# A change to a kernel

A Trainium2 kernel in Tile for eight cores. Each change is traced through the code before it is run; then its result is given, and at the end why.

## The inputs

From the reference program:

~~~python
kernel_name = 'mk_flamingo_gated_d1_seqx_r4_4ac406'
~~~

The reference program's inputs, by name, type and shape, before any split over the cores:

~~~text
x: bfloat16 [128, 128, 256]
ctx_1024: bfloat16 [128, 128, 256]
fside_Bx16xSxS2_0: bfloat16 [128, 16, 128, 128]
g_xattn: bfloat16 [1]
g_ffn: bfloat16 [1]
L0_xattn_Wq: bfloat16 [256, 256]
L0_xattn_bq: bfloat16 [256]
L0_xattn_Aq: bfloat16 [8, 256]
L0_xattn_Bq: bfloat16 [256, 8]
L0_xattn_Wk: bfloat16 [256, 256]
L0_xattn_bk: bfloat16 [256]
L0_xattn_Ak: bfloat16 [8, 256]
L0_xattn_Bk: bfloat16 [256, 8]
L0_xattn_Wv: bfloat16 [256, 256]
L0_xattn_bv: bfloat16 [256]
L0_xattn_Av: bfloat16 [8, 256]
L0_xattn_Bv: bfloat16 [256, 8]
L0_ffn_Wg: bfloat16 [256, 8]
L0_ffn_bg: bfloat16 [8]
L0_ffn_W1: bfloat16 [8, 256, 256]
L0_ffn_b1: bfloat16 [8, 256]
L0_ffn_W2: bfloat16 [8, 256, 256]
L0_ffn_b2: bfloat16 [8, 256]
~~~

## The kernel

This version passes the check below.

~~~python
from concourse import bass, mybir, masks
from concourse.libnrt import ArmIdentity
from concourse.kernels.custom_comms.operand import get_peer_info
from contextlib import ExitStack
F32, BF16, I32, U32 = mybir.dt.float32, mybir.dt.bfloat16, mybir.dt.int32, mybir.dt.uint32
ALU = mybir.AluOpType
ACTF = mybir.ActivationFunctionType
AX = mybir.AxisListType
ET = mybir.EngineType
NB = 16
GA, GB = 8, 6
GC = NB - GA - GB
EPS = 1e-5
BIG = 1e30
LO, HI = 1e-25, 1e25
SLOT = list(range(GA)) + [GA + GC + i for i in range(GB)] + [GA + i for i in range(GC)]
NF = 16
def input_shard_spec():
    return {}
def _chip_cores(n):
    return {ArmIdentity(k, n=n).logical: ArmIdentity(k, n=n).pa for k in range(n)}
def kernel(tc, ins, outs):
    nc = tc.nc
    ins = {k: v[tuple(slice(None) for _ in v.shape)] for k, v in ins.items()}
    x, ctx, bias = ins["x"], ins["ctx_1024"], ins["fside_Bx16xSxS2_0"]
    out = outs[0]
    cores = _chip_cores(128)
    with ExitStack() as st:
        pid = nc.sync.partition_id()
        const = st.enter_context(tc.tile_pool(name="const", bufs=1))
        acts = st.enter_context(tc.tile_pool(name="acts", bufs=1))
        io = st.enter_context(tc.tile_pool(name="io", bufs=3))
        bpool = st.enter_context(tc.tile_pool(name="bpool", bufs=4))
        wk = st.enter_context(tc.tile_pool(name="wk", bufs=2))
        ppool = st.enter_context(tc.tile_pool(name="ppool", bufs=2))
        sm = st.enter_context(tc.tile_pool(name="sm", bufs=2))
        psS = st.enter_context(tc.tile_pool(name="psS", bufs=1, space=bass.MemoryType.PSUM))
        psO = st.enter_context(tc.tile_pool(name="psO", bufs=1, space=bass.MemoryType.PSUM))
        psM = st.enter_context(tc.tile_pool(name="psM", bufs=3, space=bass.MemoryType.PSUM))
        dram = st.enter_context(tc.tile_pool(name="dram", bufs=1, space=bass.MemoryType.DRAM))
        x1 = acts.tile([128, NB, 256], F32, name="x1")
        rcpall = acts.tile([128, NB, 16], F32, name="rcpall")
        OW = NB * 256 + NF
        obuf = acts.tile([128, OW], BF16, name="obuf")
        recv = acts.tile([128, 7, OW], BF16, name="recv")
        st.enter_context(tc.manual_schedule())
        def load_xc(b0, n, dyn=None):
            s = bass.ds(pid * NB + b0, n) if dyn is None else bass.ds(dyn, n)
            xg = io.tile([128, 4, 256], BF16, name="xg", bufs=4)[:, 0:n, :]
            nc.sync.dma_start(out=xg, in_=x[s].rearrange("b q c -> q b c"))
            cg = io.tile([128, 4, 256], BF16, name="cg", bufs=2)[:, 0:n, :]
            nc.sync.dma_start(out=cg, in_=ctx[s].rearrange("b q c -> q b c"))
            return xg, cg
        def load_bias(b):
            bt = bpool.tile([128, 4, 512], BF16, name="bt")
            nc.sync.dma_start(out=bt[:], in_=bias[bass.ds(pid * NB + b, 1)].rearrange("o (r h) (q j) k -> (o h q) r (j k)", r=4, j=4))
            return bt
        warm = const.tile([128, 1], F32, name="warm")
        nc.vector.memset(warm[:], 0.0)
        nc.scalar.activation(warm[:], warm[:], ACTF.Exp)
        wl = {}
        for i, n in enumerate("kqv"):
            bb = recv[:, i, 1024:1040].rearrange("p (c r) -> p c r", c=2)
            a = recv[0:8, i, 512:768]
            if n != "v":
                nc.scalar.dma_start(out=bb, in_=ins[f"L0_xattn_B{n}"].rearrange("(c o) r -> o c r", c=2))
                nc.scalar.dma_start(out=a, in_=ins[f"L0_xattn_A{n}"][:, :])
            w = recv[:, i, 0:512].rearrange("p (c h) -> p c h", c=2)
            if n == "k":
                xcs = {0: load_xc(0, 4)}
            nc.sync.dma_start(out=w, in_=ins[f"L0_xattn_W{n}"].rearrange("(c o) h -> o c h", c=2))
            wl[n] = (w, a, bb)
        for key, t in (("B", wl["v"][2]), ("A", wl["v"][1])):
            nc.sync.dma_start(out=t, in_=ins["L0_xattn_Bv"].rearrange("(c o) r -> o c r", c=2) if key == "B" else ins["L0_xattn_Av"][:, :])
        bts = {0: load_bias(0)}
        xcs[1] = load_xc(4, 4)
        bts |= {b: load_bias(b) for b in (1, 2)}
        ident = const.tile([128, 128], BF16, name="ident")
        masks.make_identity(nc, ident[:])
        stage = const.tile([128, 128], BF16, name="stage")
        nc.vector.memset(stage[:], 0.0)
        pidx = const.tile([128, 1], I32, name="pidx")
        nc.gpsimd.iota(pidx[:], pattern=[[0, 1]], base=0, channel_multiplier=1)
        for i, n in enumerate("qk"):
            nc.gpsimd.dma_start(out=stage[2 * i:2 * i + 2, :].rearrange("c (r j) -> c r j", r=4),
                                in_=ins[f"L0_xattn_b{n}"].rearrange("(r c j) -> c r j", r=4, c=2))
        nc.gpsimd.dma_start(out=stage[4:20, :], in_=ins["L0_ffn_b1"].rearrange("e (c p) -> (e c) p", c=2))
        def row(name, n, key):
            t = const.tile([128, n], BF16, name=name)
            nc.gpsimd.dma_start(out=t[:], in_=ins[key].flatten().rearrange("(o n) -> o n", o=1).broadcast_to((128, n)))
            return t
        g2 = const.tile([128, 2], BF16, name="g2")
        for i, k in enumerate(("g_xattn", "g_ffn")):
            nc.gpsimd.dma_start(out=g2[:, i:i + 1], in_=ins[k].flatten().rearrange("(o n) -> o n", o=1).broadcast_to((128, 1)))
        bvrow = row("bvrow", 256, "L0_xattn_bv")
        pmask = const.tile([128, 2], F32, name="pmask")
        nc.vector.tensor_scalar(pidx[:], pidx[:], 4, 1, ALU.logical_shift_right, ALU.bitwise_and)
        nc.vector.tensor_copy(pmask[:, 1:2], pidx[:])
        nc.vector.tensor_scalar(pmask[:, 0:1], pmask[:, 1:2], -1.0, 1.0, ALU.mult, ALU.add)
        tg = const.tile([128, 2], F32, name="tg")
        wT = {}
        lora = {}
        def lora_b(n):
            i = "kqv".index(n)
            bb = wl[n][2]
            lora[n] = recv[0:8, i, 768:1024]
            bps = psM.tile([8, 256], BF16, name="pm")
            for c in range(2):
                nc.tensor.transpose(bps[:, c * 128:(c + 1) * 128], bb[:, c, :], ident[:])
            nc.scalar.activation(lora[n], bps[:], ACTF.Copy, scale=2.0)
        def weight(n):
            w, a, _ = wl[n]
            wt = const.tile([128, 2, 256], BF16, name=f"wt{n}")
            for hc in range(2):
                ps = psM.tile([128, 256], F32, name="pm")
                for oc in range(2):
                    nc.tensor.matmul(ps[:, oc * 128:(oc + 1) * 128], lhsT=w[:, oc, hc * 128:(hc + 1) * 128], rhs=ident[:],
                                     start=oc == 0, stop=False, skip_group_check=True)
                nc.tensor.matmul(ps[:], lhsT=a[:, hc * 128:(hc + 1) * 128], rhs=lora[n], start=False, stop=True, skip_group_check=True)
                if n == "v":
                    nc.scalar.activation(wt[:, hc, :], ps[:], ACTF.Copy, scale=tg[:, 0:1])
                else:
                    nc.scalar.activation(
                        wt[:, hc, :].rearrange("p (c r j) -> p c r j", c=2, r=4),
                        ps[:].rearrange("p (r c j) -> p c r j", r=4, c=2),
                        ACTF.Copy, scale=0.25 if n == "q" else 1.0)
            wT[n] = wt
        bcols = const.tile([128, 20], F32, name="bcols")
        def bias_columns():
            stp = psM.tile([128, 128], BF16, name="pm")
            nc.tensor.transpose(stp[:], stage[:], ident[:])
            nc.vector.tensor_copy(bcols[:], stp[:, 0:20])
            for c in range(2):
                nc.vector.tensor_scalar(bqm[:, 2 * c:2 * c + 2], pmask[:], bcols[:, c:c + 1], 0.25, ALU.mult, ALU.mult)
        bqm = const.tile([128, 4], F32, name="bqm")
        bcol = {"k": bcols[:, 2:4]}
        b1c = bcols[:, 4:20]
        bvt = const.tile([128, 256], F32, name="bvt")
        vaug = acts.tile([128, 8, 16, 17], BF16, name="vaug")
        nc.gpsimd.memset(vaug[:, :, :, 16:17], 1.0)
        ntA, ntB = GA + 7, GB + 7
        nc.vector.memset(obuf[:, NB * 256:OW], 0.0)
        nc.vector.memset(recv[:, :, NB * 256:OW], 0.0)
        def ob(b):
            return obuf[:, SLOT[b] * 256:SLOT[b] * 256 + 256]
        def norm_steps(srcs, dst, tag, eng, seng=None):
            n = len(srcs)
            mv = sm.tile([128, n, 2], F32, name=f"mv{tag}")
            w = sm.tile([128, n], F32, name=f"rw{tag}")
            y = sm.tile([128, n], F32, name=f"ry{tag}")
            t = sm.tile([128, n], F32, name=f"rt{tag}")
            s6 = sm.tile([128, n, 6], F32, name=f"s6{tag}")
            stats = [lambda i=i: nc.vector.bn_stats(s6[:, i, :], srcs[i]) for i in range(n)]
            stats += [lambda i=i: nc.vector.bn_aggr(mv[:, i, :], s6[:, i, :]) for i in range(n)]
            chain = [lambda: eng.tensor_scalar(w[:], mv[:, :, 1], EPS, None, ALU.add),
                     lambda: eng.tensor_scalar(y[:].bitcast(I32), w[:].bitcast(I32), -0.5, float(0x5F3759DF), ALU.mult, ALU.add),
                     lambda: eng.tensor_scalar(w[:], w[:], -0.5, None, ALU.mult)]
            for _ in range(2):
                chain += [lambda: eng.tensor_tensor(t[:], y[:], y[:], ALU.mult),
                          lambda: eng.tensor_tensor(t[:], t[:], w[:], ALU.mult)]
                if eng is nc.vector:
                    chain += [lambda: eng.scalar_tensor_tensor(y[:], t[:], 1.5, y[:], ALU.add, ALU.mult)]
                else:
                    chain += [lambda: eng.tensor_scalar(t[:], t[:], 1.5, None, ALU.add),
                              lambda: eng.tensor_tensor(y[:], t[:], y[:], ALU.mult)]
            scale = [lambda i=i: (seng or eng).tensor_scalar(dst[:, i, :], srcs[i], mv[:, i, 0:1], y[:, i:i + 1], ALU.subtract, ALU.mult)
                     for i in range(n)]
            return stats, chain, scale
        def run(*lists):
            for fs in lists:
                for f in fs:
                    f()
        def weave(chain, other):
            res, k = [], 0
            for i, f in enumerate(chain):
                res.append(f)
                k2 = (i + 1) * len(other) // len(chain)
                res += other[k:k2]
                k = k2
            return res + other[k:]
        def project(xc, n, va, eng, tag, split=False):
            xg, cg = xc
            N = n * 128
            xn = wk.tile([128, 4, 256], BF16, name="xn")[:, 0:n, :]
            xT = wk.tile([128, 2, 512], BF16, name="xT", bufs=1)[:, :, 0:N]
            cT = wk.tile([128, 2, 512], BF16, name="cT")[:, :, 0:N]
            kT = [wk.tile([128, 512], BF16, name=f"kT{c}")[:, 0:N] for c in range(2)]
            qbd = [wk.tile([128, 2, 512], BF16, name=f"qbd{c}")[:, :, 0:N] for c in range(2)]
            norm = norm_steps([xg[:, i, :] for i in range(n)], xn, tag, eng)
            def tr(src, dst):
                pt = psM.tile([128, 2, N], BF16, name="pm")
                for kc in range(2):
                    for i in range(n):
                        nc.tensor.transpose(pt[:, kc, i * 128:(i + 1) * 128], src[:, i, kc * 128:(kc + 1) * 128], ident[:])
                nc.vector.tensor_copy(dst, pt[:])
            def k(c):
                pk = psM.tile([128, N], F32, name="pm")
                for kc in range(2):
                    nc.tensor.matmul(pk[:], lhsT=wT["k"][:, kc, c * 128:(c + 1) * 128], rhs=cT[:, kc, :], start=kc == 0, stop=kc == 1)
                nc.scalar.activation(kT[c], pk[:], ACTF.Identity, bias=bcol["k"][:, c:c + 1])
            def q(c):
                pq = psM.tile([128, N], F32, name="pm")
                for kc in range(2):
                    nc.tensor.matmul(pq[:], lhsT=wT["q"][:, kc, c * 128:(c + 1) * 128], rhs=xT[:, kc, :], start=kc == 0, stop=kc == 1)
                for par in range(2):
                    if split and par == 1:
                        nc.vector.tensor_scalar(qbd[c][:, par, :], pq[:], pmask[:, par:par + 1], bqm[:, 2 * c + par:2 * c + par + 1], ALU.mult, ALU.add)
                    else:
                        nc.scalar.activation(qbd[c][:, par, :], pq[:], ACTF.Identity, bias=bqm[:, 2 * c + par:2 * c + par + 1], scale=pmask[:, par:par + 1])
            def v(i):
                m = min(2, n - i)
                pv = psM.tile([128, m, 256], F32, name="pm")
                for u in range(m):
                    for kc in range(2):
                        nc.tensor.matmul(pv[:, u, :], lhsT=cT[:, kc, (i + u) * 128:(i + u + 1) * 128], rhs=wT["v"][:, kc, :],
                                         start=u == 0 and kc == 0, stop=u == m - 1 and kc == 1, skip_group_check=True)
                nc.vector.tensor_tensor(
                    va[:, i:i + m, :, 0:16], pv[:].rearrange("p u (h d) -> p u h d", h=16),
                    bvt[:].rearrange("p (u h d) -> p u h d", u=1, h=16).broadcast_to((128, m, 16, 16)), ALU.add)
            return dict(res=(xg, kT, qbd), norm=norm, tr=[lambda: tr(cg, cT), lambda: tr(xn, xT)],
                        k=[lambda c=c: k(c) for c in range(2)], q=[lambda c=c: q(c) for c in range(2)],
                        v=[lambda i=i: v(i) for i in range(0, n, 2)])
        def scores(b, pr):
            xg, kT, qbd = pr
            i = b % 4
            bt = bts[b]
            S2 = [psS.tile([128, 2, 512], F32, name=f"S{i}") for i in range(2)]
            S = [S2[r // 2][:, r % 2, :] for r in range(4)]
            for c in range(2):
                for r in range(4):
                    nc.tensor.matmul(S[r][:, c * 256:(c + 1) * 256],
                                     lhsT=kT[c][32 * r:32 * r + 32, i * 128:(i + 1) * 128],
                                     rhs=qbd[c][32 * r:32 * r + 32, :, i * 128:(i + 1) * 128],
                                     start=c == 0, stop=False, skip_group_check=True)
            for r in range(4):
                sv = S[r].rearrange("k (p j) -> k p j", j=4)
                for j in range(4):
                    nc.tensor.matmul(sv[:, :, j], lhsT=bt[:, r, j * 128:(j + 1) * 128], rhs=ident[:],
                                     start=False, stop=j == 3, skip_group_check=True)
            P = ppool.tile([128, 4, 512], BF16, name="P")
            for i in range(2):
                nc.scalar.activation(P[:, 2 * i:2 * i + 2, :], S2[i][:], ACTF.Exp)
            return P
        def pv(P, va, rcp, xin, x1out):
            O = psO.tile([128, 16, 17], F32, name="O")
            for h in range(16):
                nc.tensor.matmul(O[:, h, :], lhsT=P[:, h // 4, (h % 4) * 128:(h % 4 + 1) * 128], rhs=va[:, h, :],
                                 start=h == 0, stop=h == 15, skip_group_check=True)
            nc.vector.reciprocal(rcp, O[:, :, 16])
            on = sm.tile([128, 16, 16], F32, name="on")
            nc.vector.tensor_tensor(on[:], O[:, :, 0:16], rcp.unsqueeze(2).broadcast_to((128, 16, 16)), ALU.mult)
            nc.gpsimd.tensor_tensor(x1out, on[:].rearrange("p h d -> p (h d)"), xin, ALU.add)
        def pre(x1s, x2, lg, eng=nc.vector):
            n = len(x1s)
            x2T = wk.tile([128, 2, 256], BF16, name="x2T")[:, :, 0:n * 128]
            norm = norm_steps(x1s, x2, f"f{n}", eng, nc.vector)
            def tr():
                pt = psM.tile([128, 2, n * 128], BF16, name="pm")
                for i in range(n):
                    for kc in range(2):
                        nc.tensor.transpose(pt[:, kc, i * 128:(i + 1) * 128], x2[:, i, kc * 128:(kc + 1) * 128], ident[:])
                nc.vector.tensor_copy(x2T, pt[:])
            def gate():
                L = psM.tile([128, n, 8], F32, name="pm")
                for i in range(n):
                    for kc in range(2):
                        nc.tensor.matmul(L[:, i, :], lhsT=x2T[:, kc, i * 128:(i + 1) * 128], rhs=wg[:, kc, :],
                                         start=i == 0 and kc == 0, stop=i == n - 1 and kc == 1, skip_group_check=True)
                nc.vector.tensor_tensor(lg, L[:], bgrow[:].unsqueeze(1).broadcast_to((128, n, 8)), ALU.add)
            return dict(x2T=x2T, norm=norm, tr=tr, gate=gate)
        def onehot(lg, n, oh):
            bl = lambda t: t.unsqueeze(2).broadcast_to((128, n, 8))
            mx = sm.tile([128, n], F32, name=f"mx{n}")
            eq = sm.tile([128, n, 8], F32, name=f"eq{n}")
            return [lambda: nc.vector.tensor_reduce(mx[:], lg, AX.X, ALU.max),
                    lambda: nc.vector.tensor_tensor(eq[:], lg, bl(mx[:]), ALU.is_equal),
                    lambda: nc.vector.tensor_tensor(eq[:], eq[:], desc[:].unsqueeze(1).broadcast_to((128, n, 8)), ALU.mult),
                    lambda: nc.vector.tensor_reduce(mx[:], eq[:], AX.X, ALU.max),
                    lambda: nc.vector.tensor_tensor(oh, eq[:], bl(mx[:]), ALU.is_equal)]
        def dispatch(g, lg, x2, nb):
            nt = nb + 7
            bc = lambda t: t.unsqueeze(1).broadcast_to((128, nb, 8))
            oh = sm.tile([128, nb, 8], BF16, name=f"oh{g}", bufs=1)
            pos = sm.tile([128, nb], U32, name=f"pos{g}", bufs=1)
            te = sm.tile([128, nt], I32, name=f"te{g}", bufs=1)
            t8 = [sm.tile([128, 8], F32, name=f"t8{i}{g}", bufs=1) for i in range(4)]
            cnt, incl, base, zero8 = t8
            ci = sm.tile([128, 8], I32, name=f"ci{g}", bufs=1)
            ps_ = sm.tile([128, nb, 8], F32, name=f"ps_{g}", bufs=1)
            posf = sm.tile([128, nb], F32, name=f"posf{g}", bufs=1)
            tj = sm.tile([128, nt, 8], F32, name=f"tj{g}", bufs=1)
            tef = sm.tile([128, nt], F32, name=f"tef{g}", bufs=1)
            C = []
            def count():
                C.append(psM.tile([128, nb + 1, 8], F32, name="pm"))
                nc.tensor.matmul(C[0][:, 0:nb, :], lhsT=trif[:], rhs=oh[:], start=True, stop=False, skip_group_check=True)
                for i in range(nb):
                    nc.tensor.matmul(C[0][:, i + 1:nb + 1, :], lhsT=ones[:], rhs=oh[:, i:i + 1, :].broadcast_to((128, nb - i, 8)),
                                     start=False, stop=i == nb - 1, skip_group_check=True)
            v = nc.vector
            where = [lambda: v.tensor_scalar(ci[:], C[0][:, nb, :], 127.0, None, ALU.add),
                     lambda: v.memset(zero8[:], 0.0),
                     lambda: v.tensor_scalar(ci[:], ci[:], 7, 7, ALU.logical_shift_right, ALU.logical_shift_left),
                     lambda: v.tensor_copy(cnt[:], ci[:]),
                     lambda: v.tensor_tensor_scan(incl[:], cnt[:], zero8[:], 0.0, ALU.add, ALU.add),
                     lambda: v.tensor_tensor(base[:], incl[:], cnt[:], ALU.subtract),
                     lambda: v.tensor_tensor(ps_[:], C[0][:, 0:nb, :], bc(base[:]), ALU.add),
                     lambda: v.tensor_tensor(ps_[:], ps_[:], oh[:], ALU.mult),
                     lambda: v.tensor_reduce(posf[:], ps_[:], AX.X, ALU.add),
                     lambda: v.tensor_copy(pos[:], posf[:]),
                     lambda: v.tensor_tensor(tj[:], jt[:, 0:nt].unsqueeze(2).broadcast_to((128, nt, 8)),
                                             incl[:].unsqueeze(1).broadcast_to((128, nt, 8)), ALU.is_ge),
                     lambda: v.tensor_reduce(tef[:], tj[:], AX.X, ALU.add),
                     lambda: v.tensor_scalar(te[:], tef[:], 7.0, None, ALU.min)]
            sc = []
            def scatter(i):
                d = nc.gpsimd.indirect_dma_start(
                    out=xsort[:], out_offset=bass.IndirectOffsetOnAxis(ap=pos[:, i:i + 1], axis=0),
                    in_=x2[:, i, :], in_offset=None)
                for p in sc:
                    tc.declare_no_dep(d.ins, p.ins, reason="positions are unique")
                sc.append(d)
            return dict(pos=pos, te=te, hot=onehot(lg[:], nb, oh[:]), count=count, where=where,
                        scatter=[lambda i=i: scatter(i) for i in range(nb)])
        def load_sorted(nt, t0=0, t1=None):
            xs = []
            for t in range(t0, t1 or nt, 8):
                n = min(8, nt - t)
                buf = bpool.tile([128, 4, 512], BF16, name="bt")[:].rearrange("p a (b c) -> p (a b) c", c=256)
                nc.sync.dma_start(out=buf[:, 0:n, :], in_=xsort[t * 128:(t + n) * 128, :].rearrange("(t p) c -> p t c", p=128))
                xs += [buf[:, i, :] for i in range(n)]
            return xs
        def tiles(g, nt, te, xs, hooks, eng):
            es, xsTs, hTs, ybuf, phs, late = [], {}, {}, [None], [None], []
            def tr(j):
                if j % 8 == 0:
                    _, vals = nc.values_load_multi_w_load_instructions(
                        te[0:1, j:min(j + 8, nt)], engines=[ET.PE, ET.Activation, ET.DVE], min_val=0, max_val=7,
                        skip_runtime_bounds_check_because="a sum of at most 8 comparisons, clamped to 7")
                    es.extend(vals)
                pt = psM.tile([128, 2, 128], BF16, name="pm")
                for kc in range(2):
                    nc.tensor.transpose(pt[:, kc, :], xs[j][:, kc * 128:(kc + 1) * 128], ident[:])
                xsTs[j] = sm.tile([128, 2, 128], BF16, name="xsT", bufs=4)
                nc.vector.tensor_copy(xsTs[j][:], pt[:])
            def mm1(j):
                e = es[j]
                if j % 2 == 0:
                    phs[0] = psS.tile([128, 2, 512], F32, name=f"S{j // 2 % 2}")
                ph = phs[0][:, j % 2, 0:256].rearrange("p (c t) -> p c t", c=2)
                for ic in range(2):
                    for kc in range(2):
                        nc.tensor.matmul(ph[:, ic, :], lhsT=w1[:, bass.ds(e, 1), kc, ic * 128:(ic + 1) * 128].rearrange("p o i -> p (o i)"),
                                         rhs=xsTs[j][:, kc, :], start=ic == 0 and kc == 0, stop=ic == 1 and kc == 1, skip_group_check=True)
                hTs[j] = sm.tile([128, 2, 128], BF16, name="hT", bufs=3)
                for ic in range(2):
                    nc.scalar.activation(hTs[j][:, ic, :], ph[:, ic, :], ACTF.Gelu, bias=b1c[:, bass.ds(e * 2 + ic, 1)])
            def mm2(j):
                e = es[j]
                py = psM.tile([128, 256], F32, name="pm")
                for ic in range(2):
                    nc.tensor.matmul(py[:], lhsT=hTs[j][:, ic, :], rhs=w2[:, bass.ds(e, 1), ic, :].rearrange("p o i -> p (o i)"), start=ic == 0, stop=ic == 1)
                if j % 8 == 0:
                    ybuf[0] = bpool.tile([128, 4, 512], BF16, name="bt")[:].rearrange("p a (b c) -> p (a b) c", c=256)
                nc.vector.scalar_tensor_tensor(ybuf[0][:, j % 8, :], py[:], tg[:, 1:2], b2t[:, bass.ds(e * 256, 256)], ALU.mult, ALU.add)
                if j % 4 == 3 or j == nt - 1:
                    t = j // 4 * 4
                    src = ybuf[0][:, t % 8:j % 8 + 1, :]
                    late.append(lambda: eng.dma_start(out=ysort[g][t * 128:(j + 1) * 128, :].rearrange("(t p) c -> p t c", p=128), in_=src))
            for j in range(nt + 3):
                if j < nt:
                    tr(j)
                if 0 <= j - 2 < nt:
                    mm1(j - 2)
                if late:
                    late.pop()()
                if 0 <= j - 3 < nt:
                    mm2(j - 3)
                for f in hooks.get(j, ()):
                    f()
            late.pop()()
        def gather(g, b0, nb, pos):
            yts = {}
            def get(i):
                yts[i] = sm.tile([128, 256], BF16, name="yt", bufs=8)
                nc.gpsimd.indirect_dma_start(
                    out=yts[i][:], out_offset=None, in_=ysort[g][:],
                    in_offset=bass.IndirectOffsetOnAxis(ap=pos[:, i:i + 1], axis=0))
            def add(i):
                nc.vector.tensor_tensor(ob(b0 + i), x1[:, b0 + i, :], yts[i][:], ALU.add)
            return [lambda i=i: get(i) for i in range(nb)], [lambda i=i: add(i) for i in range(nb)]
        def dense(lg, x2T, n, x1s, outs_):
            N = n * 128
            hot = onehot(lg, n, ohp[:, 0:n, 0:8])
            ohT = sm.tile([128, 256], BF16, name="ohT", bufs=1)[:, 0:N]
            ohm = sm.tile([128, 256], BF16, name="ohm", bufs=1)[:, 0:N]
            pyc = []
            def prep():
                pt = psM.tile([128, N], BF16, name="pm")
                for i in range(n):
                    nc.tensor.transpose(pt[:, i * 128:(i + 1) * 128], ohp[:, i, :], ident[:])
                nc.vector.tensor_copy(ohT, pt[:])
                nc.vector.tensor_scalar(ohm, pt[:], -1.0, None, ALU.add)
            hTs, phs = {}, [None]
            def mm1(e):
                if e % 2 == 0:
                    phs[0] = psS.tile([128, 2, 512], F32, name=f"S{e // 2 % 2}")
                ph = phs[0][:, e % 2, 0:2 * N].rearrange("p (c t) -> p c t", c=2)
                for ic in range(2):
                    for kc in range(2):
                        nc.tensor.matmul(ph[:, ic, :], lhsT=w1[:, e, kc, ic * 128:(ic + 1) * 128], rhs=x2T[:, kc, :],
                                         start=ic == 0 and kc == 0, stop=False, skip_group_check=True)
                    nc.tensor.matmul(ph[:, ic, :], lhsT=bsel[:, e, :], rhs=ohm, start=False, stop=ic == 1, skip_group_check=True)
                hTs[e] = sm.tile([128, 2, 256], BF16, name="hTd", bufs=3)[:, :, 0:N]
                for ic in range(2):
                    nc.scalar.activation(hTs[e][:, ic, :], ph[:, ic, :], ACTF.Gelu, bias=b1c[:, 2 * e + ic:2 * e + ic + 1])
            def mm2(e):
                for i in range(n):
                    for ic in range(2):
                        nc.tensor.matmul(pyc[0][:, i, :], lhsT=hTs[e][:, ic, i * 128:(i + 1) * 128], rhs=w2[:, e, ic, :],
                                         start=False, stop=e == 7 and i == n - 1 and ic == 1, skip_group_check=True)
            def start():
                pyc.append(psO.tile([128, n, 256], F32, name="O"))
                for i in range(n):
                    nc.tensor.matmul(pyc[0][:, i, :], lhsT=ohT[:, i * 128:(i + 1) * 128], rhs=b2p[:], start=i == 0, stop=False, skip_group_check=True)
            def main():
                mm1(0)
                start()
                for e in range(1, 10):
                    if e < 8:
                        mm1(e)
                    if e >= 2:
                        mm2(e - 2)
            def evac():
                for i in range(n):
                    nc.vector.scalar_tensor_tensor(outs_[i], pyc[0][:, i, :], tg[:, 1:2], x1s[i], ALU.mult, ALU.add)
            return hot, prep, main, evac
        span = {"A": (0, GA, 0), "C": (GA, GA + GC, 0), "B": (GA + GC, NB, NF)}
        first = {"A": 0, "B": GA, "C": GA + GB}
        def pieces(g, cuts):
            s0, s1, f = span[g]
            e = [0] + cuts + [s1 - s0]
            return [(s0 + i, s0 + j, slice((s0 + i) * 256, (s0 + j) * 256 + (f if s0 + j == s1 else 0))) for i, j in zip(e, e[1:])]
        out_r = out[:, :, :].rearrange("(r b) q c -> q r b c", r=8)
        def ship(g, part, sems, cc, enter=False):
            s0, s1, cs = part
            b0 = first[g] + s0 - span[g][0]
            cols = slice(s0 * 256, s1 * 256)
            for arm in tc.SwitchCoreId([ET.Pool, ET.SP], n=128):
                me = arm.logical % 8
                base = arm.logical - me
                if me != 0:
                    info = get_peer_info(arm.pa, cores[base])
                    cc.remote_dma(recv[:, me - 1, cs], obuf[:, cs], remote_sem=sems[me // 4],
                                  pid=info.peer_pid, routing_id=info.peer_routing_id, dma_engine_mask=info.peer_dma_mask)
                else:
                    if enter:
                        cc.wait_entry_barrier(synchronizes=[recv[:]])
                    nc.sync.dma_start(out=out_r[:, 0, b0:b0 + s1 - s0, :], in_=obuf[:, cols].rearrange("p (b c) -> p b c", c=256))
                    for sem, r0, r1 in ((sems[0], 1, 4), (sems[1], 4, 8)):
                        total = sum(bin(get_peer_info(cores[base + r], cores[base]).peer_dma_mask).count("1") for r in range(r0, r1))
                        cc.wait_inc(sem, total, acquire=[recv[:, r0 - 1:r1 - 1, cs]])
                        for r in range(r0, r1):
                            nc.sync.dma_start(out=out_r[:, r, b0:b0 + s1 - s0, :], in_=recv[:, r - 1, cols].rearrange("p (b c) -> p b c", c=256))
        x2g = {"A": wk.tile([128, GA, 256], BF16, name="x2A", bufs=1), "B": wk.tile([128, GB, 256], BF16, name="x2B", bufs=1),
               "C": wk.tile([128, GC, 256], BF16, name="x2C", bufs=1)}
        lgg = {"A": sm.tile([128, GA, 8], F32, name="lgA", bufs=1), "B": sm.tile([128, GB, 8], F32, name="lgB", bufs=1),
               "C": sm.tile([128, GC, 8], F32, name="lgC", bufs=1)}
        def group(b):
            return "A" if b < GA else "B" if b < GA + GB else "C"
        Ps, pres, proj = {}, {}, {}
        before = {b: [] for b in range(NB + 2)}
        behind = {b: [] for b in range(NB + 2)}
        late_pool = {b: [] for b in range(NB + 2)}
        late_dve = {b: [] for b in range(NB + 2)}
        def finish_pv(b):
            pv(Ps[b], vaug[:, b % 8], rcpall[:, b, :], proj[b // 4]["res"][0][:, b % 4, :], x1[:, b, :])
        def new_pre(p, eng=nc.vector):
            g = group(p)
            i = p - first[g]
            pres[p] = pre([x1[:, p, :], x1[:, p + 1, :]], x2g[g][:, i:i + 2, :], lgg[g][:, i:i + 2, :], eng)
            return pres[p]
        def step(b):
            if b + 3 < NB:
                bts[b + 3] = load_bias(b + 3)
            if b % 4 == 0 and b + 8 < NB:
                xcs[b // 4 + 2] = load_xc(b + 8, 4)
            s, pg = b % 4, b // 4 + 1
            other, chain, head, tail = [], [], [], []
            if pg < 4:
                p = proj[pg]
                behind[b] += (p["tr"], p["k"], p["q"][0:1] + p["v"][0:1], p["q"][1:] + p["v"][1:])[s] if pg > 1 or s > 1 else (p["tr"][0:1], p["tr"][1:] + p["k"])[s]
            if s == 1 and pg + 1 < 4:
                proj[pg + 1] = project(xcs[pg + 1], 4, vaug[:, 4 * ((pg + 1) % 2):4 * ((pg + 1) % 2) + 4], nc.gpsimd, "a")
            if s in (1, 2) and pg + 1 < 4:
                n = proj[pg + 1]["norm"]
                i = s - 1
                other += n[0][2 * i:2 * i + 2] + n[0][4 + 2 * i:6 + 2 * i]
                if i == 1:
                    late_pool[b] += n[1] + n[2][0:1]
                    late_pool[b + 1] += n[2][1:]
            if b % 2 == 1 and b >= 3:
                n = new_pre(b - 3)["norm"]
                head, chain, tail = n[0], n[1], n[2]
                behind[b].append(pres[b - 3]["tr"])
                behind[b + 1].insert(0, pres[b - 3]["gate"])
            Ps[b] = scores(b, proj[b // 4]["res"])
            if b == GA + 2:
                late_dve[b] += dA["hot"]
            if b == GA + 3:
                dA["count"]()
                other = weave(dA["where"], weave(chain, other) if chain else other)
                chain = []
                late_pool[b] += dA["scatter"][0:2]
                late_pool[b + 1] += dA["scatter"][2:5]
                late_pool[b + 2] += dA["scatter"][5:]
            run(head, weave(chain, other) if chain else other, tail, before[b])
            if b > 0:
                finish_pv(b - 1)
            run(behind[b], late_dve[b], late_pool[b])
        proj[0] = p0 = project(xcs[0], 4, vaug[:, 0:4], nc.vector, "a0", True)
        lora_b("k")
        run(p0["norm"][0], p0["tr"][0:1])
        weight("k")
        bias_columns()
        lora_b("q")
        run(p0["norm"][1], p0["norm"][2])
        weight("q")
        run(p0["k"], p0["tr"][1:], p0["q"])
        lora_b("v")
        nc.scalar.activation(tg[:], g2[:], ACTF.Tanh)
        weight("v")
        nc.vector.tensor_scalar(bvt[:], bvrow[:], tg[:, 0:1], None, ALU.mult)
        run(p0["v"])
        proj[1] = project(xcs[1], 4, vaug[:, 4:8], nc.vector, "a0")
        run(*proj[1]["norm"])
        ones = const.tile([128, 128], BF16, name="ones")
        nc.gpsimd.memset(ones[:], 1.0)
        trif = const.tile([128, 128], BF16, name="trif")
        nc.gpsimd.affine_select(trif[:], ones[:], pattern=[[1, 128]], base=0, channel_multiplier=-1,
                                compare_op=ALU.is_gt, fill=0.0)
        bgrow = row("bgrow", 8, "L0_ffn_bg")
        wg = const.tile([128, 2, 8], BF16, name="wg")
        nc.gpsimd.dma_start(out=wg[:], in_=ins["L0_ffn_Wg"].rearrange("(k p) e -> p k e", k=2))
        b2p = const.tile([128, 256], BF16, name="b2p")
        nc.vector.memset(b2p[:], 0.0)
        nc.gpsimd.dma_start(out=b2p[0:8, :], in_=ins["L0_ffn_b2"][:, :])
        b2t = const.tile([128, 2048], BF16, name="b2t")
        w1 = const.tile([128, 8, 2, 256], BF16, name="w1")
        w2 = const.tile([128, 8, 2, 256], BF16, name="w2")
        xsort = dram.tile([ntA * 128, 256], BF16, name="xsort")
        ysort = {"A": dram.tile([ntA * 128, 256], BF16, name="ysortA"), "B": dram.tile([ntB * 128, 256], BF16, name="ysortB")}
        zt = const.tile([128, 256], BF16, name="zt")
        nc.vector.memset(zt[:], 0.0)
        desc = const.tile([128, 8], F32, name="desc")
        for e in range(8):
            nc.vector.memset(desc[:, e:e + 1], float(8 - e))
        jt = const.tile([128, 16], F32, name="jt")
        ji = const.tile([128, 16], I32, name="ji")
        nc.gpsimd.iota(ji[:], pattern=[[128, 16]], base=0, channel_multiplier=0)
        nc.vector.tensor_copy(jt[:], ji[:])
        bsel = const.tile([128, 8, 128], BF16, name="bsel")
        nc.gpsimd.memset(bsel[:], BIG)
        nc.gpsimd.affine_select(bsel[:], bsel[:], pattern=[[-1, 8], [0, 128]], base=0, channel_multiplier=1,
                                compare_op=ALU.is_equal, fill=0.0)
        ohp = const.tile([128, 2, 128], BF16, name="ohp")
        nc.vector.memset(ohp[:], 0.0)
        dA = dispatch("A", lgg["A"], x2g["A"], GA)
        dB = dispatch("B", lgg["B"], x2g["B"], GB)
        with tc.collective(replica_groups=[list(range(8))], shared_outs=[recv[:]], sems=14) as cc:
            sems = [cc.sems[i:i + 2] for i in range(0, 14, 2)]
            for b in range(NB):
                if b == 3:
                    nc.sync.dma_start(out=b2t[:], in_=ins["L0_ffn_b2"].flatten().rearrange("(o n) -> o n", o=1).broadcast_to((128, 2048)))
                if b == 7:
                    before[b].append(lambda: nc.vector.tensor_scalar(b2t[:], b2t[:], tg[:, 1:2], None, ALU.mult))
                if b in (4, 5):
                    h = ntA // 2 if b == 4 else ntA - ntA // 2
                    r0 = 0 if b == 4 else ntA // 2
                    nc.sync.dma_start(out=xsort[r0 * 128:(r0 + h) * 128, :].rearrange("(t p) c -> p t c", p=128),
                                      in_=zt[:].rearrange("p (t c) -> p t c", t=1).broadcast_to((128, h, 256)))
                if 8 <= b < 12:
                    w, n = ((w1, "1"), (w2, "2"))[(b - 8) // 2]
                    h = 4 * (b % 2)
                    nc.sync.dma_start(out=w[:, h:h + 4], in_=ins[f"L0_ffn_W{n}"][h:h + 4].rearrange("e (k p) i -> p e k i", k=2))
                if b == 15:
                    xsA = load_sorted(ntA)
                step(b)
            def flag():
                ok = sm.tile([128, NB * 16], BF16, name="okt", bufs=1)
                rv = rcpall[:].rearrange("p b h -> p (b h)")
                nc.vector.tensor_scalar(ok[:], rv, LO, None, ALU.is_ge)
                nc.vector.scalar_tensor_tensor(ok[:], rv, HI, ok[:], ALU.is_le, ALU.mult)
                okm = sm.tile([128, 1], F32, name="okm", bufs=1)
                nc.vector.tensor_reduce(okm[:], ok[:], AX.X, ALU.min)
                nc.vector.tensor_scalar(obuf[:, NB * 256:NB * 256 + 1], okm[:], -1.0, 1.0, ALU.mult, ALU.add)
            xsB = []
            nC = new_pre(14, nc.gpsimd)
            w, cC = dB["where"], nC["norm"][1]
            hotC, prepC, mainC, evacC = dense(lgg["C"][:], nC["x2T"], GC, [x1[:, GA + GB + i, :] for i in range(GC)], [ob(GA + GB + i) for i in range(GC)])
            tiles("A", ntA, dA["te"], xsA, {
                0: [lambda: finish_pv(15)] + behind[16], 1: dB["hot"][0:2], 2: dB["hot"][2:], 3: [dB["count"]], 4: w[0:4], 5: w[4:7],
                6: w[7:10] + dB["scatter"], 7: w[10:], 8: nC["norm"][0] + cC, 13: nC["norm"][2] + [lambda: xsB.extend(load_sorted(ntB, 0, 8))],
                14: [nC["tr"]], 15: [nC["gate"]], 16: hotC[0:2], 17: hotC[2:]}, nc.sync)
            xsB += load_sorted(ntB, 8)
            prepC()
            gA, aA = gather("A", 0, GA, dA["pos"])
            pA, pB, (pC,) = pieces("A", [2, 5]), pieces("B", [2, 4]), pieces("C", [])
            run(gA)
            hooks = {5 + i: [f] for i, f in enumerate(aA)}
            hooks[6].append(lambda: ship("A", pA[0], sems[0], cc, True))
            hooks[9].append(lambda: ship("A", pA[1], sems[1], cc))
            hooks[12].append(lambda: ship("A", pA[2], sems[2], cc))
            hooks.setdefault(14, []).append(flag)
            tiles("B", ntB, dB["te"], xsB, hooks, nc.gpsimd)
            gB, aB = gather("B", GA, GB, dB["pos"])
            run(gB)
            mainC()
            for i in range(3):
                run(aB[2 * i:2 * i + 2])
                ship("B", pB[i], sems[3 + i], cc)
            evacC()
            fl = sm.tile([128, 1], F32, name="fl", bufs=1)
            nc.vector.tensor_reduce(fl[:], recv[:, :, NB * 256:NB * 256 + 1].rearrange("p r o -> p (r o)"), AX.X, ALU.max)
            flb = sm.tile([128, 1], BF16, name="flb", bufs=1)
            nc.vector.tensor_tensor(flb[:], fl[:], obuf[:, NB * 256:NB * 256 + 1], ALU.max)
            fp = psM.tile([128, 1], F32, name="pm")
            nc.tensor.matmul(fp[:], lhsT=ones[:], rhs=flb[:], start=True, stop=True)
            fi = sm.tile([128, 1], I32, name="fi", bufs=1)
            nc.vector.tensor_copy(fi[:], fp[:])
            ship("C", pC, sems[6], cc)
        bad = nc.values_load(fi[0:1, 0:1], min_val=0, max_val=128)
        with tc.If(bad > 0):
            with tc.For_i(0, 128) as b:
                xc = load_xc(0, 1, dyn=b)
                bn = recv[:, 0, 0:2048].rearrange("p (h k) -> p h k", h=16)
                nc.sync.dma_start(out=bn, in_=bias[bass.ds(b, 1)].rearrange("o h q k -> (o q) h k"))
                p = project(xc, 1, vaug[:, 0:1], nc.vector, "a1")
                xg, kT, qbd = p["res"]
                run(*p["norm"], p["tr"], p["k"], p["q"], p["v"])
                Sb = x1[:, 2:10, :].rearrange("p b c -> p (b c)").rearrange("p (h k) -> p h k", h=16)
                for r in range(4):
                    S = psS.tile([128, 2, 512], F32, name=f"S{r % 2}")[:, 0, :].rearrange("p (h k) -> p h k", h=4)
                    for c in range(2):
                        for par in range(2):
                            nc.tensor.matmul(S[:, 2 * c + par, :], lhsT=qbd[c][32 * r:32 * r + 32, par, :],
                                             rhs=kT[c][32 * r:32 * r + 32, :], start=c == 0 and par == 0, stop=c == 1 and par == 1,
                                             skip_group_check=True)
                    nc.vector.tensor_tensor(Sb[:, 4 * r:4 * r + 4, :], S, bn[:, 4 * r:4 * r + 4, :], ALU.add)
                m = sm.tile([128, 16], F32, name="fbm", bufs=1)
                nc.vector.tensor_reduce(m[:], Sb, AX.X, ALU.max)
                nc.vector.tensor_tensor(Sb, Sb, m[:].unsqueeze(2).broadcast_to((128, 16, 128)), ALU.subtract)
                Pq = recv[:, 1, 0:2048].rearrange("p (h k) -> p h k", h=16)
                nc.scalar.activation(Pq, Sb, ACTF.Exp)
                P = ppool.tile([128, 4, 512], BF16, name="P")
                for r in range(4):
                    pt = psM.tile([128, 512], BF16, name="pm")
                    for h in range(4):
                        nc.tensor.transpose(pt[:, h * 128:(h + 1) * 128], Pq[:, 4 * r + h, :], ident[:])
                    nc.vector.tensor_copy(P[:, r, :], pt[:])
                pv(P, vaug[:, 0], rcpall[:, 0, :], xg[:, 0, :], x1[:, 0, :])
                x2f = wk.tile([128, 1, 256], BF16, name="x2f", bufs=1)
                lgf = sm.tile([128, 1, 8], F32, name="lgf", bufs=1)
                p = pre([x1[:, 0, :]], x2f[:], lgf[:])
                run(*p["norm"], [p["tr"], p["gate"]])
                of = sm.tile([128, 256], BF16, name="of", bufs=1)
                hot, prep, main, evac = dense(lgf[:], p["x2T"], 1, [x1[:, 0, :]], [of[:]])
                run(hot, [prep, main, evac])
                nc.sync.dma_start(out=out[bass.ds(b, 1)].rearrange("o q c -> (o q) c"), in_=of[:])
~~~

## The check

Each version is built for the chip and then run in the instruction-level simulator with its race detector on. The run must end, and the outputs must be finite and agree with the reference within bounds. A version can fail by a data race, a semaphore race, a deadlock, NaN or inf, wrong values, a read of memory that it has not written, or a refusal by the build. The simulator fills memory that was never written with NaN and refuses most reads of bytes that still belong to an earlier tile. Tile gives a tile its slot at its first write; tiles of one tag take their slots in the order in which the code first writes them, while other ready work may be reordered; a deadlock over slots is found when the kernel is built. The race detector takes semaphore waits and drains, with what follows from them, as order. Queue order serves between TensorE's matmuls and transposes, except in the row-tile case below; on another engine it does not order a compute instruction's write after an earlier compute instruction's read, whatever the distance. It also counts as data races, when nothing orders them, two engines on one PSUM bank and 32-partition quadrant, reads included; two matmuls from different row tiles of one tiling mode into one bank and quadrant; and two Pool instructions in which different Q7 cores both read or both write the same 16 partitions, the cores being counted from each operand's start partition. A wait on an engine's compute instruction covers its earlier compute instructions. Most reads of SBUF or PSUM bytes last written under another tensor's name are refused, padding included.

## Change 1, to the kernel above

~~~diff
--- before.py
+++ after.py
@@ -178,7 +178,7 @@
                 res += other[k:k2]
                 k = k2
             return res + other[k:]
-        def project(xc, n, va, eng, tag, split=False):
+        def project(xc, n, va, eng, tag, seng=None):
             xg, cg = xc
             N = n * 128
             xn = wk.tile([128, 4, 256], BF16, name="xn")[:, 0:n, :]
@@ -186,27 +186,29 @@
             cT = wk.tile([128, 2, 512], BF16, name="cT")[:, :, 0:N]
             kT = [wk.tile([128, 512], BF16, name=f"kT{c}")[:, 0:N] for c in range(2)]
             qbd = [wk.tile([128, 2, 512], BF16, name=f"qbd{c}")[:, :, 0:N] for c in range(2)]
-            norm = norm_steps([xg[:, i, :] for i in range(n)], xn, tag, eng)
-            def tr(src, dst):
-                pt = psM.tile([128, 2, N], BF16, name="pm")
+            norm = norm_steps([xg[:, i, :] for i in range(n)], xn, tag, eng, seng)
+            def tr(src, dst, i0=0, i1=n):
+                M = (i1 - i0) * 128
+                pt = psM.tile([128, 2, M], BF16, name="pm")
                 for kc in range(2):
-                    for i in range(n):
-                        nc.tensor.transpose(pt[:, kc, i * 128:(i + 1) * 128], src[:, i, kc * 128:(kc + 1) * 128], ident[:])
-                nc.vector.tensor_copy(dst, pt[:])
+                    for i in range(i0, i1):
+                        nc.tensor.transpose(pt[:, kc, (i - i0) * 128:(i - i0 + 1) * 128], src[:, i, kc * 128:(kc + 1) * 128], ident[:])
+                nc.vector.tensor_copy(dst[:, :, i0 * 128:i1 * 128], pt[:])
             def k(c):
                 pk = psM.tile([128, N], F32, name="pm")
                 for kc in range(2):
                     nc.tensor.matmul(pk[:], lhsT=wT["k"][:, kc, c * 128:(c + 1) * 128], rhs=cT[:, kc, :], start=kc == 0, stop=kc == 1)
                 nc.scalar.activation(kT[c], pk[:], ACTF.Identity, bias=bcol["k"][:, c:c + 1])
-            def q(c):
-                pq = psM.tile([128, N], F32, name="pm")
+            def q(c, i0=0, i1=n, split=False):
+                cols = slice(i0 * 128, i1 * 128)
+                pq = psM.tile([128, (i1 - i0) * 128], F32, name="pm")
                 for kc in range(2):
-                    nc.tensor.matmul(pq[:], lhsT=wT["q"][:, kc, c * 128:(c + 1) * 128], rhs=xT[:, kc, :], start=kc == 0, stop=kc == 1)
+                    nc.tensor.matmul(pq[:], lhsT=wT["q"][:, kc, c * 128:(c + 1) * 128], rhs=xT[:, kc, cols], start=kc == 0, stop=kc == 1)
                 for par in range(2):
                     if split and par == 1:
-                        nc.vector.tensor_scalar(qbd[c][:, par, :], pq[:], pmask[:, par:par + 1], bqm[:, 2 * c + par:2 * c + par + 1], ALU.mult, ALU.add)
+                        nc.vector.tensor_scalar(qbd[c][:, par, cols], pq[:], pmask[:, par:par + 1], bqm[:, 2 * c + par:2 * c + par + 1], ALU.mult, ALU.add)
                     else:
-                        nc.scalar.activation(qbd[c][:, par, :], pq[:], ACTF.Identity, bias=bqm[:, 2 * c + par:2 * c + par + 1], scale=pmask[:, par:par + 1])
+                        nc.scalar.activation(qbd[c][:, par, cols], pq[:], ACTF.Identity, bias=bqm[:, 2 * c + par:2 * c + par + 1], scale=pmask[:, par:par + 1])
             def v(i):
                 m = min(2, n - i)
                 pv = psM.tile([128, m, 256], F32, name="pm")
@@ -217,7 +219,7 @@
                 nc.vector.tensor_tensor(
                     va[:, i:i + m, :, 0:16], pv[:].rearrange("p u (h d) -> p u h d", h=16),
                     bvt[:].rearrange("p (u h d) -> p u h d", u=1, h=16).broadcast_to((128, m, 16, 16)), ALU.add)
-            return dict(res=(xg, kT, qbd), norm=norm, tr=[lambda: tr(cg, cT), lambda: tr(xn, xT)],
+            return dict(res=(xg, kT, qbd), norm=norm, trx=lambda *r: tr(xn, xT, *r), qr=q, tr=[lambda: tr(cg, cT), lambda: tr(xn, xT)],
                         k=[lambda c=c: k(c) for c in range(2)], q=[lambda c=c: q(c) for c in range(2)],
                         v=[lambda i=i: v(i) for i in range(0, n, 2)])
         def scores(b, pr):
@@ -518,58 +520,64 @@
             if b > 0:
                 finish_pv(b - 1)
             run(behind[b], late_dve[b], late_pool[b])
-        proj[0] = p0 = project(xcs[0], 4, vaug[:, 0:4], nc.vector, "a0", True)
+        proj[0] = p0 = project(xcs[0], 4, vaug[:, 0:4], nc.vector, "a0")
         lora_b("k")
-        run(p0["norm"][0], p0["tr"][0:1])
+        run(*p0["norm"], p0["tr"][0:1])
         weight("k")
         bias_columns()
         lora_b("q")
-        run(p0["norm"][1], p0["norm"][2])
         weight("q")
-        run(p0["k"], p0["tr"][1:], p0["q"])
-        lora_b("v")
-        nc.scalar.activation(tg[:], g2[:], ACTF.Tanh)
-        weight("v")
-        nc.vector.tensor_scalar(bvt[:], bvrow[:], tg[:, 0:1], None, ALU.mult)
-        run(p0["v"])
-        proj[1] = project(xcs[1], 4, vaug[:, 4:8], nc.vector, "a0")
-        run(*proj[1]["norm"])
-        ones = const.tile([128, 128], BF16, name="ones")
-        nc.gpsimd.memset(ones[:], 1.0)
-        trif = const.tile([128, 128], BF16, name="trif")
-        nc.gpsimd.affine_select(trif[:], ones[:], pattern=[[1, 128]], base=0, channel_multiplier=-1,
-                                compare_op=ALU.is_gt, fill=0.0)
-        bgrow = row("bgrow", 8, "L0_ffn_bg")
-        wg = const.tile([128, 2, 8], BF16, name="wg")
-        nc.gpsimd.dma_start(out=wg[:], in_=ins["L0_ffn_Wg"].rearrange("(k p) e -> p k e", k=2))
-        b2p = const.tile([128, 256], BF16, name="b2p")
-        nc.vector.memset(b2p[:], 0.0)
-        nc.gpsimd.dma_start(out=b2p[0:8, :], in_=ins["L0_ffn_b2"][:, :])
-        b2t = const.tile([128, 2048], BF16, name="b2t")
-        w1 = const.tile([128, 8, 2, 256], BF16, name="w1")
-        w2 = const.tile([128, 8, 2, 256], BF16, name="w2")
-        xsort = dram.tile([ntA * 128, 256], BF16, name="xsort")
-        ysort = {"A": dram.tile([ntA * 128, 256], BF16, name="ysortA"), "B": dram.tile([ntB * 128, 256], BF16, name="ysortB")}
-        zt = const.tile([128, 256], BF16, name="zt")
-        nc.vector.memset(zt[:], 0.0)
-        desc = const.tile([128, 8], F32, name="desc")
-        for e in range(8):
-            nc.vector.memset(desc[:, e:e + 1], float(8 - e))
-        jt = const.tile([128, 16], F32, name="jt")
-        ji = const.tile([128, 16], I32, name="ji")
-        nc.gpsimd.iota(ji[:], pattern=[[128, 16]], base=0, channel_multiplier=0)
-        nc.vector.tensor_copy(jt[:], ji[:])
-        bsel = const.tile([128, 8, 128], BF16, name="bsel")
-        nc.gpsimd.memset(bsel[:], BIG)
-        nc.gpsimd.affine_select(bsel[:], bsel[:], pattern=[[-1, 8], [0, 128]], base=0, channel_multiplier=1,
-                                compare_op=ALU.is_equal, fill=0.0)
-        ohp = const.tile([128, 2, 128], BF16, name="ohp")
-        nc.vector.memset(ohp[:], 0.0)
+        p0["trx"](0, 1)
+        run(p0["k"])
+        for c in range(2):
+            p0["qr"](c, 0, 1, True)
+        def first_v():
+            lora_b("v")
+            nc.scalar.activation(tg[:], g2[:], ACTF.Tanh)
+            weight("v")
+            nc.vector.tensor_scalar(bvt[:], bvrow[:], tg[:, 0:1], None, ALU.mult)
+        behind[0] += [lambda: p0["trx"](1, 4), lambda: p0["qr"](0, 1, 4, True), lambda: p0["qr"](1, 1, 4, True), first_v] + p0["v"]
+        proj[1] = project(xcs[1], 4, vaug[:, 4:8], nc.gpsimd, "a0", nc.vector)
+        late_dve[0] += proj[1]["norm"][0]
+        late_pool[0] += proj[1]["norm"][1]
+        before[1] += proj[1]["norm"][2]
         dA = dispatch("A", lgg["A"], x2g["A"], GA)
         dB = dispatch("B", lgg["B"], x2g["B"], GB)
         with tc.collective(replica_groups=[list(range(8))], shared_outs=[recv[:]], sems=14) as cc:
             sems = [cc.sems[i:i + 2] for i in range(0, 14, 2)]
             for b in range(NB):
+                if b == 2:
+                    ones = const.tile([128, 128], BF16, name="ones")
+                    nc.gpsimd.memset(ones[:], 1.0)
+                    trif = const.tile([128, 128], BF16, name="trif")
+                    nc.gpsimd.affine_select(trif[:], ones[:], pattern=[[1, 128]], base=0, channel_multiplier=-1,
+                                            compare_op=ALU.is_gt, fill=0.0)
+                    bgrow = row("bgrow", 8, "L0_ffn_bg")
+                    wg = const.tile([128, 2, 8], BF16, name="wg")
+                    nc.gpsimd.dma_start(out=wg[:], in_=ins["L0_ffn_Wg"].rearrange("(k p) e -> p k e", k=2))
+                    b2p = const.tile([128, 256], BF16, name="b2p")
+                    nc.vector.memset(b2p[:], 0.0)
+                    nc.gpsimd.dma_start(out=b2p[0:8, :], in_=ins["L0_ffn_b2"][:, :])
+                    b2t = const.tile([128, 2048], BF16, name="b2t")
+                    w1 = const.tile([128, 8, 2, 256], BF16, name="w1")
+                    w2 = const.tile([128, 8, 2, 256], BF16, name="w2")
+                    xsort = dram.tile([ntA * 128, 256], BF16, name="xsort")
+                    ysort = {"A": dram.tile([ntA * 128, 256], BF16, name="ysortA"), "B": dram.tile([ntB * 128, 256], BF16, name="ysortB")}
+                    zt = const.tile([128, 256], BF16, name="zt")
+                    nc.vector.memset(zt[:], 0.0)
+                    desc = const.tile([128, 8], F32, name="desc")
+                    for e in range(8):
+                        nc.vector.memset(desc[:, e:e + 1], float(8 - e))
+                    jt = const.tile([128, 16], F32, name="jt")
+                    ji = const.tile([128, 16], I32, name="ji")
+                    nc.gpsimd.iota(ji[:], pattern=[[128, 16]], base=0, channel_multiplier=0)
+                    nc.vector.tensor_copy(jt[:], ji[:])
+                    bsel = const.tile([128, 8, 128], BF16, name="bsel")
+                    nc.gpsimd.memset(bsel[:], BIG)
+                    nc.gpsimd.affine_select(bsel[:], bsel[:], pattern=[[-1, 8], [0, 128]], base=0, channel_multiplier=1,
+                                            compare_op=ALU.is_equal, fill=0.0)
+                    ohp = const.tile([128, 2, 128], BF16, name="ohp")
+                    nc.vector.memset(ohp[:], 0.0)
                 if b == 3:
                     nc.sync.dma_start(out=b2t[:], in_=ins["L0_ffn_b2"].flatten().rearrange("(o n) -> o n", o=1).broadcast_to((128, 2048)))
                 if b == 7:
~~~

### Trace

1. Hunks in order.
- `project`: `split` gives way to `seng`, passed to `norm_steps`.
- `tr` and `q` take column ranges `i0, i1`; the `psM` tile becomes `[128, 2, M]` or `[128, M]`. The dict gains `trx` and `qr`.
- Prologue: all of p0's norm runs before the cT transpose; only column block 0 of xT and qbd is made there.
- `first_v` (lora v, Tanh, weight v, bvt), the other p0 blocks and `p0["v"]` go to `behind[0]`. proj[1]'s norm goes to `late_dve[0]`, `late_pool[0]`, `before[1]`, with its chain on Pool.
- The constants block moves into the loop at `b == 2`, inside `with tc.collective(... shared_outs=[recv[:]] ...)`.

2. Range arithmetic. `trx(0, 1)`: M = 128, `pt` is 2·128 bf16 = 512 B, copied to xT columns 0:128. `trx(1, 4)`: M = 384, 1536 B, columns 128:512. `qr(c, 0, 1)` writes qbd columns 0:128; `qr(c, 1, 4)` uses 384 fp32 = 1536 B, within one 2 KiB bank, and writes 128:512. Default `i1=n` gives 0:N with the old shapes, so proj[1..3] and the fallback are unchanged. The fallback calls `p["q"]` without split, which goes to ScalarE for both parities; legal operands.

3. Does `scores(0)` read unwritten qbd? It takes `i*128:(i+1)*128` with i = 0, so columns 0:128, written for both parities and both c by `qr(c, 0, 1, True)`. kT is written over all 512 columns by `run(p0["k"])`. `scores(1)` reads 128:256, written in `behind[0]` before step 1. Covered.

4. Does the order within step 0 serve V? `behind[0]` is trx, qr, qr, `first_v`, two v's, then step appends `p["tr"][0:1]` of proj[1]. `bvt` and `wT["v"]` are made in `first_v` before `p0["v"]`. `finish_pv(0)` occurs in step 1, after vaug[:, 0:4] is filled. `tg` is written by Tanh before `weight("v")` scales with it. The order holds.

5. proj[1]: stats in `late_dve[0]`, chain in `late_pool[0]`, scale in `before[1]`, xn transpose in `behind[1]` (`p["tr"][1:] + p["k"]`), q and v in `behind[2]` and `behind[3]` (s = 2 gives `q[0:1]+v[0:1]`, s = 3 the rest). `scores(4)` comes after. The Pool chain uses `tensor_scalar` and `tensor_tensor` on SBUF only; the Pool branch avoids `scalar_tensor_tensor`. The two instances of the "a0" statistics fit bufs=2. No missing producer.

6. Could slots form a cycle? xT has bufs=1: p0's xT is last read by `qr(1, 1, 4)` in `behind[0]`, and proj[1]'s xT is first written in `behind[1]`. xn: proj[2]'s tile needs p0's xn, released by `trx(1, 4)`. cT: proj[1]'s takes the second slot; proj[2]'s needs p0's, last read by `p0["v"]`. cg: `load_xc(8, 4)` in step 0 reuses xcs[0]'s cg, read by the prologue's `tr[0:1]`. All releases precede the claims in code.

7. Names bound at `b == 2`: are any read earlier? `dispatch` runs before the loop, yet `desc`, `jt`, `trif`, `ones` and `xsort` sit inside lambdas or nested functions. First use of `wg` and `bgrow` is the gate from b = 3, in `behind[4]`. `zt` and `xsort` are first used at b = 4, `b2t` at b = 3, w1 at b = 8. All follow the binding.

8. Now the v staging. `w = recv[:, i, 0:512]` and `a = recv[0:8, i, 512:768]`, with i = 2 for v; `lora[n] = recv[0:8, i, 768:1024]`. In `first_v`, `lora_b("v")` writes the last and reads `bb` at `recv[:, 2, 1024:1040]`; `weight("v")` reads `w` and `a`. Before the change these accesses all stood ahead of `with tc.collective(..., shared_outs=[recv[:]], ...)`. After it, `first_v` is first called from `step(0)`, inside the block. Does any line keep remote writes off recv until then?

9. Who writes recv remotely: in `ship`, every core with me != 0 does `cc.remote_dma(recv[:, me - 1, cs], obuf[:, cs], ...)` into core 0. me = 3 targets `recv[:, 2, cs]`; the A pieces are slots [0,2), [2,5), [5,8), so columns 0:512, 512:1280, 1280:2048. The first overlays W_v on core 0; the second overlays A_v, the lora product and B_v. The bytes are exactly shared.

10. What orders core 0's `first_v` before core 3's write? Core 3 has its own first_v, tiles and scatter, but those say nothing of core 0. The arrival semaphores `sems` order the write before core 0's later read, in the wrong direction. What remains is the collective's entry handshake. `shared_outs=[recv[:]]` is named when the block opens, and the ready signal can cover only accesses known there: the loads, the k and q staging and the flag memset. ACT's write of lora v and PE's reads come afterwards.

11. Might `cc.wait_entry_barrier(synchronizes=[recv[:]])` close it? It runs only in core 0's arm, at the first A ship, and it is a wait: it holds back what core 0 does after it. Nothing in the printed lines makes the peers' sends await that point on core 0. If instead the ready signal were emitted there, after the local accesses, order would exist; the body of `tc.collective` is not printed. The Trainium skill does not say; its page on the architecture's big picture says engines synchronize only through semaphores, so distance in time (core 3 sends only after 16 steps) gives no order.

12. Remaining places. SBUF totals do not grow. The split q reads one `pq` bank from ScalarE and VectorE; same-bank access by two engines is serialized by Tile, and that is a dependency on the tile. The Pool compute instructions at b = 2 have all-partition operands starting at 0, so each core keeps its own 16 partitions.

13. Weighing. The data flow, slots and names close. The one open place is recv: core 0's local write and reads of `recv[:, 2, 0:1040]` now sit inside a block that has offered recv to its peers, against core 3's remote write, with no semaphore shown between. If the signal goes out on entry, the detector meets two unordered accesses. The forecast is a data race on recv, short of certain because the moment of the ready signal lies in lines not printed.

Verdict before the run: it fails with a data race (chance of passing: 35 in 100).

### Result

The version failed with a data race.

~~~text
concourse.bass_interp.WorkerRaceCondition: Worker process crashed during simulation: 1 (exit code 1)
Worker 1 raised bass_rust.RaceCondition: Multi-core race on recv_131: prior op issued by core 0, current op issued by core 3 (detected on core 0)
WRITE(recv_131) without proper synchronization with prior op READ(recv_131) which is core 0 PE instruction #143, but this WRITE is only synchronized with core 0 PE instructions through #50.
Prior Instruction I-5504 :  PE Ldweights wait:S[DMAHW7_88]>=16 in=[dt.bfloat16@recv_131_set+8224:[[28784, 128], [1, 128]]] tile_size=(128, 128) tile_position=(0, 0)  layer=timed_kernel
Current Instruction I-2342 :  PL RemoteDMAHostgenTriggerAnt wait:S[monotonic_255]>=R[Pool_monotonic_255_cnt] out=[dt.bfloat16@recv_131_set+8224:[[28784, 128], [1, 512]]] in=[dt.bfloat16@obuf_130_set:[[4112, 128], [1, 512]]] local_sem_update=SyncUpdate(sync_type='semaphore', id=139, ant_name='DMAHOSTGEN1_88', update_mode='sem-add-imm', update_value=16, update_reg=None) dma_engine_masks=[65535] alu_ops=[0] n_srcs=[1] n_dsts=[1] dst_core_ids=[4] dst_routing_ids=[0] dst_write_sems=[101] dst_write_sem_names=['collective_0_88'] src_core_ids=[256] src_read_sems=[256] src_read_sem_names=['']  layer=ti [cut]
Prior Instruction Traceback:
File "kernel.py", line 596, in kernel
step(b)
File "kernel.py", line 522, in step
run(behind[b], late_dve[b], late_pool[b])
File "kernel.py", line 172, in run
f()
File "kernel.py", line 537, in first_v
weight("v")
File "kernel.py", line 117, in weight
nc.tensor.matmul(ps[:, oc * 128:(oc + 1) * 128], lhsT=w[:, oc, hc * 128:(hc + 1) * 128], rhs=ident[:],
~~~

## Trying a fix

Step 10 found this. The prior read by core 0's PE, #143 from `first_v`'s `weight("v")`, lies past #50; core 3's write I-2342 starts at 8224 = 2·4112, `recv[:, 2, 0:512]`. Step 0 must precede the collective's opening, so that its ready signal likely covers every v-staging access.

~~~diff
--- before.py
+++ after.py
@@ -544,7 +544,8 @@
         dA = dispatch("A", lgg["A"], x2g["A"], GA)
         dB = dispatch("B", lgg["B"], x2g["B"], GB)
+        step(0)
         with tc.collective(replica_groups=[list(range(8))], shared_outs=[recv[:]], sems=14) as cc:
             sems = [cc.sems[i:i + 2] for i in range(0, 14, 2)]
-            for b in range(NB):
+            for b in range(1, NB):
                 if b == 2:
                     ones = const.tile([128, 128], BF16, name="ones")
~~~

All reads and writes of the v staging now stand before the block, like those of k and q. The loop has no branch for b = 0, and `step(0)` uses nothing bound at b = 2, so instruction order is otherwise kept and no space is added. The Pool ready signal then waits only for earlier work, so no cycle appears. What remains is a second fault in the split queries or the deferred norm, which the trace found sound. Chance of passing: 86 in 100.

The patched version passed the check.

The run confirms that with `step(0)` ahead of the opening the whole program passes; it was not run on a chip. This cures the fault and leaves the deferred work in step 0. The block now opens after step 0 in the code. "The Pool ready signal then waits only for earlier work" guesses at left-out lines: neither its engine nor its waits are printed. The k and q staging already stood ahead, so no other place needs mending.

## Why change 1 failed

The rule that decides the case, which the message shows, is that a peer's write needs an order after every local access of those bytes that is meant to come before it, and the order given at a collective's opening reaches only accesses issued ahead of it. Before the change `lora_b("v")` and `weight("v")` stood in the prologue, ahead of the block, and that place alone protected them.

On a chip core 3 would send only after its own 16 steps and the A tiles, long after core 0's reads in step 0 would likely be done, although no semaphore guarantees it.

The trace in hindsight. The forecast was right, and by the real cause. Steps 8 to 10 decided it and hold. The message names the pair of step 9 in columns 0 to 511, against core 3's first piece.

Step 11 left the moment of the ready signal open, as the body of `tc.collective` is not printed, so steps 10 and 13 rested on a likely reading. The failing run bears it out as far as the order goes: it stops short of the reads in `first_v`. The second piece of step 9, over columns 512 to 1279, was never reported on its own. In the patched version both overlaps of bytes remain, but every local access of the v staging now stands ahead of the block.

To carry over. When work is moved across the opening of a collective that shares a buffer, list every local read and write of that buffer that now falls inside the block, and ask what orders each against the peers' writes to the same bytes: their writes after it, or it after their arrival; time elapsed gives no order.
